# A change to a kernel

A Trainium2 kernel in Tile. Each change is traced through the code before it is run; then its result is given, and at the end why.

## The inputs

From the reference program:

~~~python
kernel_name = 'mk_flamingo_gated_d1_seqx_r4_d8d570'
~~~

The reference program's inputs, by name, type and shape:

~~~text
x: float32 [32, 256, 256]
ctx_1024: float32 [32, 77, 256]
mask_BxS2_if0: int32 [32, 77]
g_xattn: float32 [1]
g_ffn: float32 [1]
L0_xattn_W: float32 [256, 256]
L0_xattn_b: float32 [256]
L0_ffn_w_in: float32 [1024, 256]
L0_ffn_w_out: float32 [256, 512]
L0_ffn_w1: float32 [1024, 256]
L0_ffn_w2: float32 [8, 256, 512]
L0_ffn_wg: float32 [2, 256]
L0_ffn_we: float32 [8, 256]
L0_ffn_gb: float32 [2]
L0_ffn_eb: float32 [8]
~~~

## The kernel

This version passes the check below. Parts that the changes do not touch are left out, as marked.

~~~python
from contextlib import ExitStack
import concourse.bass as bass
import concourse.tile as tile
from concourse import mybir
from concourse._compat import with_exitstack
from concourse.masks import make_identity
F32 = mybir.dt.float32
I32 = mybir.dt.int32
AF = mybir.ActivationFunctionType
ALU = mybir.AluOpType
AX = mybir.AxisListType
P = 128
D = 256
NC_ = D // P
NH = 16
DH = D // NH
HB = P // DH
RG = 4
CH = 5
PR = 32 // DH
HW = 2
HID = 512
NM = HID // P
NE = 8
NG = 2
EPG = NE // NG
PAIRS = [(a, b) for a in range(EPG) for b in range(a + 1, EPG)]
NP = len(PAIRS)
NB = NG * NP
REC = HID + D + 4
BB = 2
EPS = 1e-5
AHEAD = 4
MASKED = -1.0e30
ALL_MASKED = -1.0e29
@with_exitstack
def kernel_body(
    ctx: ExitStack,
    tc: tile.TileContext,
    x: bass.AP,
    vd: bass.AP,
    kbd: bass.AP,
    mask: bass.AP,
    g_xattn: bass.AP,
    g_ffn: bass.AP,
    wT: bass.AP,
    b_o: bass.AP,
    w_inT: bass.AP,
    w1T: bass.AP,
    w_outT: bass.AP,
    w2T: bass.AP,
    wrT: bass.AP,
    b_r: bass.AP,
    bk: bass.AP,
    out: bass.AP,
):
    nc = tc.nc
    NBLK, SK = mask.shape[0], mask.shape[2]
    CR = vd.shape[1]
    PK = PR * SK
    TB = x.shape[0] // NBLK
    NT = TB // P
    QT = NT // BB
    NR = NG + NE
    NTOK = x.shape[0]
    LAG = NB * (P - 1) // P
    cpool = ctx.enter_context(tc.tile_pool(name="const", bufs=1))
    p1 = ctx.enter_context(tc.tile_pool(name="p1", bufs=1))
    p2 = ctx.enter_context(tc.tile_pool(name="p2", bufs=2))
    p3 = ctx.enter_context(tc.tile_pool(name="p3", bufs=3))
    p4 = ctx.enter_context(tc.tile_pool(name="p4", bufs=4))
    p5 = ctx.enter_context(tc.tile_pool(name="p5", bufs=5))
    ps_sc = ctx.enter_context(tc.tile_pool(name="ps_sc", bufs=1, space=bass.MemoryType.PSUM))
    ps = ctx.enter_context(tc.tile_pool(name="ps", bufs=4, space=bass.MemoryType.PSUM))
    def bank(name):
        return ps.tile([P, 512], F32, tag="ps", name=name)
    REG = NTOK + P
    EMPTY = NB // 2 * REG
    rows = tc.dram_tile([EMPTY + P, REC], F32, name="rows")
    puts = {}
    def put(ins, i):
        ins = ins.ins
        for group in ("put", "get"):
            tc.declare_no_dep(ins, group=group, reason="every record has rows of its own")
        tc.add_to_no_dep_group("put", ins)
        puts.setdefault(i, []).append(ins)
    def get(ins, i):
        ins = ins.ins
        needs = [p for k, v in puts.items() if k <= i for p in v]
        for p in needs:
            tc.add_manual_dep(
                ins, p.name,
                mybir.DependencyInfo(mybir.DependencyClass.Sync, mybir.DependencyReason.DATA),
                reason="its rows are among these",
            )
        tc.declare_no_dep(ins, group="put", keep=needs, reason="its rows were full before")
        tc.add_to_no_dep_group("get", ins)
    def done_with(ins):
        ins = ins.ins
        tc.declare_no_dep(ins, group="out", reason="every token has one row of out")
        tc.add_to_no_dep_group("out", ins)
    x_v = x.rearrange("(n t p) d -> n p t d", p=P, t=NT)
    def load(i):
        s = {"i": i}
        s["x"] = p2.tile([P, NT, D], F32, tag="x", name=f"x_{i}")
        for t in range(NT):
            nc.sync.dma_start(s["x"][:, t, :], x_v[i][:, t, :])
        s["kbd"] = p2.tile([P, BB, NC_, PR, SK], F32, tag="kbd", name=f"kbd_{i}")
        nc.sync.dma_start(s["kbd"].rearrange("p b c h k -> p b (c h k)"), kbd[i])
        s["mi"] = p2.tile([P, BB, SK], I32, tag="mi", name=f"mi_{i}")
        nc.sync.dma_start(s["mi"], mask[i].partition_broadcast(P))
        s["va"] = p2.tile([CR, BB, HW, CH, 2 * PR, DH], F32, tag="va", name=f"va_{i}")
        nc.sync.dma_start(s["va"].rearrange("p b w c a d -> p b (w c a d)"), vd[i])
        return s
    tgx = cpool.tile([P, 1], F32, tag="tgx", name="tgx")
    tgf = cpool.tile([P, 1], F32, tag="tgf", name="tgf")
    bo = cpool.tile([P, D], F32, tag="bo", name="bo")
    rb = cpool.tile([P, NR], F32, tag="rb", name="rb")
    wo_sb = cpool.tile([P, NC_, D], F32, tag="wo_sb", name="wo_sb")
    wr_sb = cpool.tile([P, NC_, P // NT], F32, tag="wr_sb", name="wr_sb")
    win_sb = cpool.tile([P, NC_, 2 * HID], F32, tag="win_sb", name="win_sb")
    w1_sb = cpool.tile([P, NC_, 2 * HID], F32, tag="w1_sb", name="w1_sb")
    wout_sb = cpool.tile([P, NM, D], F32, tag="wout_sb", name="wout_sb")
    w2_sb = cpool.tile([P, NM, NE * D], F32, tag="w2_sb", name="w2_sb")
    bks = cpool.tile([P, 5, NB], F32, tag="bks", name="bks")
    nc.scalar.dma_start(tgx, g_xattn.partition_broadcast(P))
    nc.scalar.dma_start(tgf, g_ffn.partition_broadcast(P))
    nc.scalar.dma_start(bo, b_o.partition_broadcast(P))
    nc.scalar.activation(tgx, tgx, AF.Tanh)
# ... lines 130 to 144 left out
    above = cpool.tile([P, P], F32, tag="above", name="above")
# ... lines 146 to 150 left out
    ones = cpool.tile([P, P], F32, tag="ones", name="ones")
    nc.gpsimd.memset(ones, 1.0)
    tok = cpool.tile([P, NTOK // P], I32, tag="tok", name="tok")
    nc.gpsimd.iota(tok, pattern=[[P, NTOK // P]], base=0, channel_multiplier=1)
    prow = cpool.tile([P, 1], F32, tag="prow", name="prow")
# ... lines 156 to 158 left out
    MAXS = LAG + NT + NB - 1
    slot = cpool.tile([P, MAXS], F32, tag="slot", name="slot")
    nc.gpsimd.iota(
        slot, pattern=[[1, MAXS]], base=0, channel_multiplier=0, allow_small_or_imprecise_dtypes=True
    )
    unit = cpool.tile([P, NB], F32, tag="unit", name="unit")
    nc.gpsimd.memset(unit, 1.0)
    cnt0 = p2.tile([P, NB], F32, tag="cnt", name="cnt_init")
    nc.gpsimd.memset(cnt0, 0.0)
    done0 = p2.tile([P, NB], F32, tag="done", name="done_init")
    nc.gpsimd.memset(done0, 0.0)
    none = cpool.tile([P, REC], F32, tag="none", name="none")
# ... lines 171 to 174 left out
    ident = cpool.tile([P, P], F32, tag="ident", name="ident")
    make_identity(nc, ident)
    nhalf = cpool.tile([P, NT], F32, tag="nhalf", name="nhalf")
    nc.gpsimd.memset(nhalf, -0.5)
    cmask = cpool.tile([P, QT, SK], F32, tag="cmask", name="cmask")
# ... lines 180 to 185 left out
    for k in range(2):
        ws = cpool.tile([P, NH, SK + 1], F32, tag=f"ws{k}", name=f"ws{k}")
        nc.gpsimd.memset(ws[:, :, SK : SK + 1], ALL_MASKED)
        wss.append(ws)
    low = cpool.tile([P, EPG, EPG], F32, tag="low", name="low")
# ... lines 191 to 195 left out
    def stats(st, src, t):
        bn = p3.tile([P, 6], F32, tag="bn", name="bn")
        nc.vector.bn_stats(bn, src)
        nc.vector.bn_aggr(st[:, t, :], bn)
    def rstd_of(var, name):
        n = var.shape[-1]
        ve = p3.tile([P, n], F32, tag=f"ve{n}", name=f"ve_{name}")
        nc.vector.tensor_scalar_add(ve, var, EPS)
        rs = p3.tile([P, n], F32, tag=f"rs{n}", name=f"rs_{name}")
        nc.gpsimd.tensor_tensor(rs, ve, nhalf[:, :n], ALU.pow)
        return rs
    def norm(src, mean, rs):
        xn = p3.tile([P, D], F32, tag="xn", name="xn")
        nc.vector.tensor_scalar(xn, src, mean, rs, ALU.subtract, ALU.mult)
        return xn
    def turn(tiles, dst, t):
        n = len(tiles)
        pt = bank("pt")[:, : NC_ * n * P]
        for c in range(NC_):
            for k, xn in enumerate(tiles):
                nc.tensor.transpose(
                    pt[:, (c * n + k) * P : (c * n + k + 1) * P], xn[:, c * P : (c + 1) * P], ident
                )
        nc.scalar.copy(
            dst[:, :, t * P : (t + n) * P], pt.rearrange("p (c q) -> p c q", c=NC_)
        )
    def first_stats(s, t):
        if t == 0:
            s["st"] = p2.tile([P, NT, 2], F32, tag="st", name=f"st_{s['i']}")
        stats(s["st"], s["x"][:, t, :], t)
        if t + 1 == NT:
            s["rs"] = rstd_of(s["st"][:, :, 1], f"a{s['i']}")
    def bias(s):
        i = s["i"]
        pad = p1.tile([P, BB, SK], F32, tag="pad", name=f"pad_{i}")
        nc.vector.tensor_scalar(pad, s["mi"], 1.0, MASKED, ALU.is_equal, ALU.mult)
        s["mb"] = p2.tile([P, BB, QT, SK], F32, tag="mb", name=f"mb_{i}")
        for b in range(BB):
            nc.vector.tensor_tensor(
                s["mb"][:, b], cmask, pad[:, b].unsqueeze(1).to_broadcast([P, QT, SK]), ALU.add
            )
    def normed(s, t):
        s["xq"] = [
            norm(s["x"][:, k, :], s["st"][:, k, 0:1], s["rs"][:, k : k + 1]) for k in (t, t + 1)
        ]
        for k in (t, t + 1):
            nc.gpsimd.tensor_tensor(s["x"][:, k, :], s["x"][:, k, :], bo, ALU.add)
    def queries(s, t):
        if t == 0:
            s["qT"] = p1.tile([P, NC_, TB], F32, tag="qT", name=f"qT_{s['i']}")
        turn(s.pop("xq"), s["qT"], t)
    def scores(s, t):
        i, b = s["i"], t // QT
        sc = ps_sc.tile([P, RG, 512], F32, tag="sc", name=f"sc_{i}_{t}")
        for c in range(NC_):
            for g in range(RG):
                rows_ = slice(g * 32, (g + 1) * 32)
                nc.tensor.matmul(
                    sc[:, g, c * PK : (c + 1) * PK],
                    lhsT=s["qT"][rows_, c, t * P : (t + 1) * P],
                    rhs=s["kbd"][rows_, b, c].rearrange("p h k -> p (h k)"),
                    start=True,
                    stop=True,
                )
        s["sc", t] = sc
    def masked(s, t):
        ws = wss[(s["i"] * NT + t) % len(wss)]
        nc.vector.tensor_tensor(
            ws[:, :, :SK].rearrange("p (g h) k -> p g h k", g=RG),
            s.pop(("sc", t))[:, :, : NC_ * PK].rearrange("p g (h k) -> p g h k", k=SK),
            s["mb"][:, t // QT, t % QT, :].unsqueeze(1).unsqueeze(1)
            .to_broadcast([P, RG, NH // RG, SK]),
            ALU.add,
        )
        s["ws", t] = ws
    def largest(s, t):
        i = s["i"]
        mx = p2.tile([P, NH], F32, tag="mx", name=f"mx_{i}_{t}")
        nc.vector.tensor_reduce(mx, s["ws", t], AX.X, ALU.max)
        nc.vector.tensor_scalar_mul(mx, mx, -(DH**-0.5))
        s["mx", t] = mx
        s["pr", t] = p2.tile([P, NH, SK], F32, tag="pr", name=f"pr_{i}_{t}")
        s["rc", t] = p2.tile([P, NH], F32, tag="rc", name=f"rc_{i}_{t}")
    def exps(s, t, heads):
        for h in heads:
            nc.scalar.activation(
                s["pr", t][:, h, :], s["ws", t][:, h, :SK], AF.Exp,
                bias=s["mx", t][:, h : h + 1], scale=DH**-0.5,
                accum_out=s["rc", t][:, h : h + 1],
            )
    def divided(s, t):
        pr, rc = s["pr", t], s.pop(("rc", t))
        nc.vector.reciprocal(rc, rc)
        nc.vector.tensor_tensor(
            pr, pr, rc.unsqueeze(2).to_broadcast([P, NH, SK]), ALU.mult
        )
    def transposed(s, t):
        i = s["i"]
        pr = s.pop(("pr", t)).rearrange("p h k -> p (h k)")
        aT = p2.tile([CR, HW * CH, P], F32, tag="aT", name=f"aT_{i}_{t}")
        for r0 in range(0, HW * CH, 4):
            n = min(4, HW * CH - r0)
            pt = bank(f"ptr_{i}_{t}_{r0}")
            for r in range(r0, r0 + n):
                row = r // CH * HB * SK + min(r % CH * CR, HB * SK - CR)
                nc.tensor.transpose(
                    pt[:CR, (r - r0) * P : (r - r0 + 1) * P], pr[:, row : row + CR], ident
                )
            nc.scalar.copy(
                aT[:, r0 : r0 + n, :].rearrange("k r q -> k (r q)"), pt[:CR, : n * P]
            )
        s["aT", t] = aT
    parts = sorted(
        (k - (q * PK // CR), q, k)
        for q in range(HB // PR)
        for k in range(CH)
        if k * CR < (q + 1) * PK and (k + 1) * CR > q * PK
    )
    def weighted(s, t):
        i, b = s["i"], t // QT
        vT = bank(f"vT_{i}_{t}")
        aT = s.pop(("aT", t))
        for w in range(HW):
            for n, q, k in parts:
                at = (q - k * CR // PK) * PR
                nc.tensor.matmul(
                    vT[q * PR * DH : (q + 1) * PR * DH, w * P : (w + 1) * P],
                    lhsT=s["va"][:, b, w, k, at : at + PR, :].rearrange("p a d -> p (a d)"),
                    rhs=aT[:, w * CH + k, :],
                    start=(n == 0),
                    stop=(k + 1) * CR >= (q + 1) * PK,
                    tile_position=(0, q * PR * DH),
                )
        oT = p2.tile([P, D], F32, tag="oT", name=f"oT_{i}_{t}")
        nc.scalar.copy(oT, vT[:, :D])
        s["oT", t] = oT
    def o_proj(s, t):
        i = s["i"]
        oT = s.pop(("oT", t))
        po = bank(f"po_{i}_{t}")
        for w in range(HW):
            nc.tensor.matmul(
                po[:, :D],
                lhsT=oT[:, w * P : (w + 1) * P],
                rhs=wo_sb[:, w, :],
                start=(w == 0),
                stop=(w == HW - 1),
            )
        s["po", t] = po
    def residual(s, t):
        i = s["i"]
        if t == 0:
            s["x1"] = p2.tile([P, NT, D], F32, tag="x1", name=f"x1_{i}")
            s["st2"] = p2.tile([P, NT, 2], F32, tag="st2", name=f"st2_{i}")
        x1 = s["x1"][:, t, :]
        nc.vector.scalar_tensor_tensor(
            x1, s.pop(("po", t))[:, :D], tgx, s["x"][:, t, :], ALU.mult, ALU.add
        )
        st2 = s["st2"]
        stats(st2, x1, t)
        s["rs2", t] = rstd_of(st2[:, t, 1:2], f"f{i}_{t}")
    def normed2(s, t):
        s["xn", t] = norm(s["x1"][:, t, :], s["st2"][:, t, 0:1], s.pop(("rs2", t)))
    def keep(s, t):
        if t == 0:
            s["xT"] = p2.tile([P, NC_, TB], F32, tag="xT", name=f"xT_{s['i']}")
        turn([s.pop(("xn", t))], s["xT"], t)
    def logits(s):
        i = s["i"]
        RW = P // NT
        plT = bank(f"plT_{i}")
        for c in range(NC_):
            for t in range(NT):
                nc.tensor.matmul(
                    plT[t * RW : (t + 1) * RW, :P],
                    lhsT=wr_sb[:, c, :],
                    rhs=s["xT"][:, c, t * P : (t + 1) * P],
                    start=(c == 0),
                    stop=(c == NC_ - 1),
                    tile_position=(0, t * RW),
                )
        lT = p2.tile([P, P], F32, tag="lT", name=f"lT_{i}")
        nc.scalar.copy(lT, plT[:, :P])
        s["lT"] = lT
    def choice(s):
        i = s["i"]
        RW = P // NT
        pl = bank(f"pl_{i}")
        nc.tensor.transpose(pl[:, :P], s.pop("lT"), ident)
        yield
        def small(tag, *shape):
            return p2.tile([P, NT, *shape], F32, tag=tag, name=f"{tag}_{i}")
        V = nc.vector
        lg = small("lg", NR)
        V.tensor_tensor(
            lg,
            pl[:, :P].rearrange("p (t r) -> p t r", r=RW)[:, :, :NR],
            rb.unsqueeze(1).to_broadcast([P, NT, NR]),
            ALU.add,
        )
        V.tensor_scalar_max(lg, lg, -3.0e38)
# ... lines 397 to 470 left out
        V.tensor_reduce(s["wab"], wt, AX.X, ALU.add)
    def places(s):
        V = nc.vector
# ... lines 474 to 481 left out
        pos = p2.tile([P, NT, NB], F32, tag="pos", name=f"pos_{i}")
        for t in range(NT):
            V.tensor_tensor(pos[:, t, :], rank[:, t, :], state["cnt"], ALU.add)
            cnt = p2.tile([P, NB], F32, tag="cnt", name=f"cnt_{i}_{t}")
# ... lines 486 to 492 left out
        posf = p2.tile([P, NT, 1], F32, tag="posf", name=f"posf_{i}")
        V.tensor_reduce(posf, pos, AX.X, ALU.add)
        s["pos"] = p2.tile([P, NT, 1], I32, tag="posi", name=f"posi_{i}")
        V.tensor_copy(s["pos"], posf)
    def listing(out_, name, i, n, total, last):
        V = nc.vector
        def small(tag, *shape, dt=F32):
            pool = p2 if tag == "item" else p1
            return pool.tile([P, *shape], dt, tag=f"{tag}{n}", name=f"{tag}_{name}")
# ... lines 502 to 512 left out
        before = small("before", NB)
# ... lines 514 to 526 left out
        at = small("at", n, NB)
# ... lines 528 to 532 left out
        def take(j, values):
            V.tensor_tensor(other, mine, values, ALU.mult)
            V.tensor_reduce(got[:, :, j : j + 1], other, AX.X, ALU.add)
# ... lines 536 to 547 left out
        if last:
# ... lines 549 to 553 left out
            V.tensor_tensor(end, to, end, ALU.is_ge)
            V.tensor_tensor(to, to, bks[:, 3, :], ALU.mult)
            V.tensor_tensor(to, to, bks[:, 0, :], ALU.add)
            V.scalar_tensor_tensor(to, end, float(NB * REG), to, ALU.mult, ALU.add)
            toi = small("toi", NB, dt=I32)
            V.tensor_copy(toi, to)
            for b in range(NB):
                put(nc.gpsimd.indirect_dma_start(
                    out=rows,
                    out_offset=bass.IndirectOffsetOnAxis(ap=toi[:, b : b + 1], axis=0),
                    in_=none,
                    in_offset=None,
                    bounds_check=EMPTY - 1,
                    oob_is_err=False,
                ), -1)
        if not last:
            add = small("add", NB)
            V.tensor_reduce(add, mine.rearrange("p s b -> p b s"), AX.X, ALU.add)
            done = p2.tile([P, NB], F32, tag="done", name=f"done_{name}")
            V.tensor_tensor(done, state["done"], add, ALU.add)
            state["done"] = done
        out_.extend((f"{name}_{k}", item, k, i) for k in range(n))
    def dense(s):
        i = s["i"]
        s["g"] = p1.tile([P, NM, TB], F32, tag="gT", name=f"gT_{i}")
        for m in range(NM):
            ab = []
            for half in range(2):
                ab.append(bank(f"ph_{i}_{m}_{half}"))
                f0 = half * HID + m * P
                for c in range(NC_):
                    nc.tensor.matmul(
                        ab[half][:, :TB],
                        lhsT=win_sb[:, c, f0 : f0 + P],
                        rhs=s["xT"][:, c, :],
                        start=(c == 0),
                        stop=(c == NC_ - 1),
                    )
                yield True
                if half == 0:
                    sa = p2.tile([P, TB], F32, tag="sa", name=f"sa_{i}_{m}")
                    nc.scalar.activation(sa, ab[0][:, :TB], AF.Tanh, scale=0.5)
                else:
                    nc.vector.scalar_tensor_tensor(
                        sa, sa, 1.0, ab[0][:, :TB], ALU.add, ALU.mult
                    )
                    nc.vector.tensor_tensor(s["g"][:, m, :], sa, ab[1][:, :TB], ALU.mult)
                yield
        for t in range(NT):
            ab = []
            for half in range(2):
                ab.append(bank(f"pr_{i}_{t}_{half}"))
                for c in range(NC_):
                    nc.tensor.matmul(
                        ab[half],
                        lhsT=s["xT"][:, c, t * P : (t + 1) * P],
                        rhs=w1_sb[:, c, half * HID : (half + 1) * HID],
                        start=(c == 0),
                        stop=(c == NC_ - 1),
                    )
                yield True
                if half == 0:
                    sa = p2.tile([P, HID], F32, tag="sa", name=f"sr_{i}_{t}")
                    nc.scalar.activation(sa, ab[0], AF.Tanh, scale=0.5)
                    rec = p3.tile([P, REC], F32, tag="rec", name=f"rec_{i}_{t}")
                    nc.gpsimd.tensor_copy(rec[:, HID + D : HID + D + 2], s["wab"][:, t, :])
                    nc.gpsimd.tensor_copy(
                        rec[:, HID + D + 2 : HID + D + 3].bitcast(I32),
                        tok[:, i * NT + t : i * NT + t + 1],
                    )
                    nc.gpsimd.memset(rec[:, HID + D + 3 : REC], 0.0)
                else:
                    nc.vector.scalar_tensor_tensor(sa, sa, 1.0, ab[0], ALU.add, ALU.mult)
                    nc.vector.tensor_tensor(rec[:, 0:HID], sa, ab[1], ALU.mult)
                yield
            py = bank(f"pys_{i}_{t}")
            for m in range(NM):
                nc.tensor.matmul(
                    py[:, :D],
                    lhsT=s["g"][:, m, t * P : (t + 1) * P],
                    rhs=wout_sb[:, m, :],
                    start=(m == 0),
                    stop=(m == NM - 1),
                )
            yield True
            nc.vector.scalar_tensor_tensor(
                rec[:, HID : HID + D], py[:, :D], tgf, s["x1"][:, t, :], ALU.mult, ALU.add
            )
            put(nc.gpsimd.indirect_dma_start(
                out=rows,
                out_offset=bass.IndirectOffsetOnAxis(ap=s["pos"][:, t, :], axis=0),
                in_=rec,
                in_offset=None,
            ), i)
            yield
    def pair_tile(one):
        name, item, k, i = one
        r = p5.tile([P, REC], F32, tag="r", name=f"r_{name}")
        first = nc.sync.value_load(item[0:1, k, 0:1], min_val=0, max_val=EMPTY)
        get(nc.sync.dma_start(r, rows[bass.ds(first, P), :]), i)
        yield
        e_at = [
            nc.tensor.value_load(item[0:1, k, 1 + j : 2 + j], min_val=0, max_val=(NE - 1) * D)
            for j in range(2)
        ]
        yield
        ids = r[:, HID + D + 2 : HID + D + 3].bitcast(I32)
        pt = bank(f"hp_{name}")
        for m in range(NM):
            nc.tensor.transpose(pt[:, m * P : (m + 1) * P], r[:, m * P : (m + 1) * P], ident)
        hT = p2.tile([P, NM, P], F32, tag="hT", name=f"hT_{name}")
        nc.scalar.copy(hT.rearrange("p m q -> p (m q)"), pt)
        yield
        py = bank(f"py_{name}")
        for j in range(2):
            for m in range(NM):
                nc.tensor.matmul(
                    py[:, j * D : (j + 1) * D],
                    lhsT=hT[:, m, :],
                    rhs=w2_sb[:, m, bass.ds(e_at[j], D)],
                    start=(m == 0),
                    stop=(m == NM - 1),
                )
            yield
        acc = p3.tile([P, D], F32, tag="acc", name=f"acc_{name}")
        src = r[:, HID : HID + D]
        for j in range(2):
            nc.vector.scalar_tensor_tensor(
                acc,
                py[:, j * D : (j + 1) * D],
                r[:, HID + D + j : HID + D + j + 1],
                src,
                ALU.mult,
                ALU.add,
            )
            src = acc
        done_with(nc.gpsimd.indirect_dma_start(
            out=out,
            out_offset=bass.IndirectOffsetOnAxis(ap=ids, axis=0),
            in_=acc,
            in_offset=None,
            bounds_check=NTOK - 1,
            oob_is_err=False,
        ))
    def pair_tiles(gens):
        if gens:
            next(gens[0])
        for k, g in enumerate(gens):
            if k + AHEAD < len(gens):
                next(gens[k + AHEAD])
            if k + 1 < len(gens):
                next(gens[k + 1])
            next(g)
            yield True
            yield
            next(g)
            yield True
            next(g, None)
            if k + 2 < len(gens):
                next(gens[k + 2])
            yield
    def units(s, queue):
        gens = [pair_tile(k) for k in queue]
        for k, half in enumerate(dense(s)):
            if k == 4 * NM:
                for g in gens[:AHEAD]:
                    next(g)
            if k + 1 == 4 * NM + 6 * NT:
                for g in gens[:2]:
                    next(g)
            yield half
        yield from pair_tiles(gens)
    lens, begins, n_done = [0], [0], 0
    for i in range(NBLK):
        begins.append(begins[-1] + 2 * NM + 3 * NT + 2 * lens[i])
        n = max(NT * (i + 1) - LAG - n_done, 0) if i + 1 < NBLK else 0
        lens.append(n)
        n_done += n
    n_rest = NBLK * NT + NB - 1 - n_done
    events = []
    def at(place, fn, pe=False):
        events.append((place + 0.5 * pe, len(events), fn))
    def steps(gen, *places_, pe=()):
        for k, place in enumerate(places_):
            at(place, lambda: next(gen, None), pe=k in pe)
    blocks, queues, rest = {0: first, 1: second}, {0: []}, []
    def tile_events(b, t, e):
        at(e, lambda: scores(blocks[b], t), pe=True)
        at(e + 1, lambda: masked(blocks[b], t))
        at(e + 2, lambda: largest(blocks[b], t))
        for k in range(4):
            at(e + 3 + k / 2, lambda k=k: exps(blocks[b], t, range(k * 4, k * 4 + 4)))
        at(e + 5.2, lambda: divided(blocks[b], t))
        at(e + 8, lambda: transposed(blocks[b], t), pe=True)
        at(e + 10, lambda: weighted(blocks[b], t), pe=True)
        at(e + 11, lambda: o_proj(blocks[b], t), pe=True)
        at(e + 12, lambda: residual(blocks[b], t))
        at(e + 14, lambda: normed2(blocks[b], t))
        at(e + 15, lambda: keep(blocks[b], t), pe=True)
    def start_choice(b):
        blocks[b]["choice"] = choice(blocks[b])
        next(blocks[b]["choice"])
    def start_places(b):
        blocks[b]["places"] = places(blocks[b])
        next(blocks[b]["places"])
    def start_listing(b):
        s, last = blocks[b], b + 1 == NBLK
        queues[b + 1] = []
        s["listing"] = listing(
            rest if last else queues[b + 1], "last" if last else f"q{b}",
            NBLK if last else b, n_rest if last else lens[b + 1], s["cnt"], last,
        )
    def go(b, what):
        next(blocks[b][what], None)
    for b in range(NBLK):
        e = begins[b]
        gap = 3 if b < 2 else (e - begins[b - 1]) / NT
        s0 = e - 17 - (NT - 1) * gap
        if b >= 2:
            at(begins[b - 2] - 3, lambda b=b: blocks.update({b: load(b)}))
        for t in range(NT):
            at(s0 - 9 + t, lambda b=b, t=t: first_stats(blocks[b], t))
        at(s0 - 5, lambda b=b: bias(blocks[b]))
        for k, t in enumerate(range(0, NT, 2)):
            at(s0 - 4 + 2 * k, lambda b=b, t=t: normed(blocks[b], t))
            at(s0 - 4 + 2 * k, lambda b=b, t=t: queries(blocks[b], t), pe=True)
        for t in range(NT):
            tile_events(b, t, s0 + t * gap)
        at(e - 1, lambda b=b: logits(blocks[b]), pe=True)
        at(e, lambda b=b: start_choice(b), pe=True)
        for k in (1, 2, 3.5):
            at(e + k, lambda b=b: go(b, "choice"))
        at(e + 4, lambda b=b: start_places(b), pe=True)
        for k in (5, 6):
            at(e + k, lambda b=b: go(b, "places"))
        if b + 1 == NBLK or lens[b + 1]:
            at(e + 7, lambda b=b: start_listing(b))
            for k in range(5):
                at(e + 7 + k, lambda b=b: go(b, "listing"))
    events.sort(key=lambda v: v[:2])
    def due(place):
        while events and events[0][0] <= place:
            events.pop(0)[2]()
    with tc.manual_schedule(
        engines={
# ... lines 799 to 801 left out
    ):
        due(-0.5)
        now = 0
        for b in range(NBLK):
            for half in units(blocks[b], queues.get(b, [])):
                if half:
                    due(now)
                else:
                    due(now + 0.5)
                    now += 1
        assert not events
        gens = [pair_tile(k) for k in rest]
        for g in gens[:AHEAD]:
# ... lines 815 to 817 left out
        for _ in pair_tiles(gens):
# ... lines 819 to 822 left out
):
# ... lines 824 to 828 left out
    B, SQ, _ = x.shape
    SK = ctx.shape[1]
    NBLK = B // BB
    grouped = ctx.reshape(NBLK, BB, SK, D)
    heads = [
        c * HB + g * PR + a
        for w in range(HW) for g in (2 * w, 2 * w + 1) for c in range(NC_) for a in range(PR)
    ]
    CR = -(-HB * SK // CH)
# ... lines 838 to 879 left out
    for name, a in ins.items():
        a = np.ascontiguousarray(a)
        arrays[f"in_{name}"] = a
        args.append(
            nc.dram_tensor(f"in_{name}", a.shape, mybir.dt.from_np(a.dtype), kind="ExternalInput").ap()
        )
    res = nc.dram_tensor("out_0", (B * SQ, D), F32, kind="ExternalOutput").ap()
# ... lines 887 to 891 left out
~~~

## The check

Each version is built for the chip and then run in the instruction-level simulator with its race detector on. The run must end, and the outputs must be finite and agree with the reference within bounds. A version can fail by a data race, a semaphore race, a deadlock, NaN or inf, wrong values, a read of memory that it has not written, or a refusal by the build. The simulator fills memory that was never written with NaN and refuses most reads of bytes that still belong to an earlier tile. Tile gives a tile its slot at its first write; tiles of one tag take their slots in the order in which the code first writes them, while other ready work may be reordered; a deadlock over slots is found when the kernel is built. The race detector takes semaphore waits and drains, with what follows from them, as order. Queue order serves between TensorE's matmuls and transposes, except in the row-tile case below; on another engine it does not order a compute instruction's write after an earlier compute instruction's read, whatever the distance. It also counts as data races, when nothing orders them, two engines on one PSUM bank and 32-partition quadrant, reads included; two matmuls from different row tiles of one tiling mode into one bank and quadrant; and two Pool instructions in which different Q7 cores both read or both write the same 16 partitions, the cores being counted from each operand's start partition. A wait on an engine's compute instruction covers its earlier compute instructions. Most reads of SBUF or PSUM bytes last written under another tensor's name are refused, padding included.

## Change 1, to the kernel above

~~~diff
--- before.py
+++ after.py
@@ -33,6 +33,30 @@
 AHEAD = 4
 MASKED = -1.0e30
 ALL_MASKED = -1.0e29
+PLACES = {
+    "s0": (8, 17, 17, 17, 17, 17),
+    "gap": (3, 3, 5, 5, 5.5, 7),
+    "stats": (-9, -9, -9, -9, -9, -9), "stats_gap": (1, 1, 1, 1, 1, 1),
+    "bias": (-5, -5, -5, -5, -5, -5),
+    "normed": (-4, -4, -4, -4, -4, -4), "normed_gap": (2, 2, 2, 2, 2, 2),
+    "queries": (-4, -4, -4, -4, -4, -4), "queries_copy": (0, 0, 0, 0, 0, 0),
+    "scores": (0, 0, 0, 0, 0, 0),
+    "masked": (1, 1, 1, 1, 1, 1), "largest": (2, 2, 2, 2, 2, 2),
+    "exps": (3, 3, 3, 3, 3, 3), "exps_gap": (0.5, 0.5, 0.5, 0.5, 0.5, 0.5),
+    "divided": (5.2, 5.2, 5.2, 5.2, 5.2, 5.2),
+    "transposed": (8, 8, 8, 8, 8, 8), "aT": (0, 0, 0, 0, 0, 0),
+    "weighted": (10, 10, 10, 10, 10, 10), "oT": (0, 0, 0, 0, 0, 0),
+    "o_proj": (11, 11, 11, 11, 11, 11),
+    "residual": (12, 12, 12, 12, 12, 12), "stats2": (12, 12, 12, 12, 12, 12),
+    "normed2": (14, 14, 14, 14, 14, 14),
+    "keep": (15, 15, 15, 15, 15, 15), "xT": (0, 0, 0, 0, 0, 0),
+    "logits": (11, -1, -1, -1, -1, -1), "lT": (0, 0, 0, 0, 0, 0),
+    "choice": (12, 0, 0, 0, 0, 0), "choice1": (13, 1, 1, 1, 1, 1), "choice2": (14, 2, 2, 2, 2, 2),
+    "choice3": (14.5, 3.5, 3.5, 3.5, 3.5, 3.5),
+    "places": (15, 4, 4, 4, 4, 4), "places1": (16, 5, 5, 5, 5, 5), "places2": (16, 6, 6, 6, 6, 6),
+    "listing": (7, 7, 7, 7, 7, 7), "listing_gap": (1, 1, 1, 1, 1, 1),
+    "load": (3, 3, 3, 3, 3, 3),
+}
 @with_exitstack
 def kernel_body(
     ctx: ExitStack,
@@ -216,7 +240,7 @@
                 nc.tensor.transpose(
                     pt[:, (c * n + k) * P : (c * n + k + 1) * P], xn[:, c * P : (c + 1) * P], ident
                 )
-        nc.scalar.copy(
+        return lambda: nc.scalar.copy(
             dst[:, :, t * P : (t + n) * P], pt.rearrange("p (c q) -> p c q", c=NC_)
         )
     def first_stats(s, t):
@@ -243,7 +267,7 @@
     def queries(s, t):
         if t == 0:
             s["qT"] = p1.tile([P, NC_, TB], F32, tag="qT", name=f"qT_{s['i']}")
-        turn(s.pop("xq"), s["qT"], t)
+        s["qT", t] = turn(s.pop("xq"), s["qT"], t)
     def scores(s, t):
         i, b = s["i"], t // QT
         sc = ps_sc.tile([P, RG, 512], F32, tag="sc", name=f"sc_{i}_{t}")
@@ -301,7 +325,7 @@
                 nc.tensor.transpose(
                     pt[:CR, (r - r0) * P : (r - r0 + 1) * P], pr[:, row : row + CR], ident
                 )
-            nc.scalar.copy(
+            s["aTc", t, r0 // 4] = lambda r0=r0, n=n, pt=pt: nc.scalar.copy(
                 aT[:, r0 : r0 + n, :].rearrange("k r q -> k (r q)"), pt[:CR, : n * P]
             )
         s["aT", t] = aT
@@ -326,8 +350,10 @@
                     stop=(k + 1) * CR >= (q + 1) * PK,
                     tile_position=(0, q * PR * DH),
                 )
-        oT = p2.tile([P, D], F32, tag="oT", name=f"oT_{i}_{t}")
-        nc.scalar.copy(oT, vT[:, :D])
+        s["vT", t] = vT
+    def gathered(s, t):
+        oT = p2.tile([P, D], F32, tag="oT", name=f"oT_{s['i']}_{t}")
+        nc.scalar.copy(oT, s.pop(("vT", t))[:, :D])
         s["oT", t] = oT
     def o_proj(s, t):
         i = s["i"]
@@ -351,15 +377,16 @@
         nc.vector.scalar_tensor_tensor(
             x1, s.pop(("po", t))[:, :D], tgx, s["x"][:, t, :], ALU.mult, ALU.add
         )
+    def stats2(s, t):
         st2 = s["st2"]
-        stats(st2, x1, t)
+        stats(st2, s["x1"][:, t, :], t)
         s["rs2", t] = rstd_of(st2[:, t, 1:2], f"f{i}_{t}")
     def normed2(s, t):
         s["xn", t] = norm(s["x1"][:, t, :], s["st2"][:, t, 0:1], s.pop(("rs2", t)))
     def keep(s, t):
         if t == 0:
             s["xT"] = p2.tile([P, NC_, TB], F32, tag="xT", name=f"xT_{s['i']}")
-        turn([s.pop(("xn", t))], s["xT"], t)
+        s["xT", t] = turn([s.pop(("xn", t))], s["xT"], t)
     def logits(s):
         i = s["i"]
         RW = P // NT
@@ -374,8 +401,10 @@
                     stop=(c == NC_ - 1),
                     tile_position=(0, t * RW),
                 )
-        lT = p2.tile([P, P], F32, tag="lT", name=f"lT_{i}")
-        nc.scalar.copy(lT, plT[:, :P])
+        s["plT"] = plT
+    def turned(s):
+        lT = p2.tile([P, P], F32, tag="lT", name=f"lT_{s['i']}")
+        nc.scalar.copy(lT, s.pop("plT")[:, :P])
         s["lT"] = lT
     def choice(s):
         i = s["i"]
@@ -573,79 +602,101 @@
             V.tensor_tensor(done, state["done"], add, ALU.add)
             state["done"] = done
         out_.extend((f"{name}_{k}", item, k, i) for k in range(n))
-    def dense(s):
+    def shared(s, t0, n):
         i = s["i"]
-        s["g"] = p1.tile([P, NM, TB], F32, tag="gT", name=f"gT_{i}")
+        if t0 == 0:
+            s["g"] = p1.tile([P, NM, TB], F32, tag="gT", name=f"gT_{i}")
+        cols = slice(t0 * P, (t0 + n) * P)
         for m in range(NM):
             ab = []
             for half in range(2):
-                ab.append(bank(f"ph_{i}_{m}_{half}"))
+                ab.append(bank(f"ph_{i}_{m}_{half}_{t0}"))
                 f0 = half * HID + m * P
                 for c in range(NC_):
                     nc.tensor.matmul(
-                        ab[half][:, :TB],
+                        ab[half][:, : n * P],
                         lhsT=win_sb[:, c, f0 : f0 + P],
-                        rhs=s["xT"][:, c, :],
+                        rhs=s["xT"][:, c, cols],
                         start=(c == 0),
                         stop=(c == NC_ - 1),
                     )
+                if n < NT and half == 0:
+                    continue
                 yield True
-                if half == 0:
-                    sa = p2.tile([P, TB], F32, tag="sa", name=f"sa_{i}_{m}")
-                    nc.scalar.activation(sa, ab[0][:, :TB], AF.Tanh, scale=0.5)
-                else:
+                if half == 0 or n < NT:
+                    sa = p2.tile([P, TB], F32, tag="sa", name=f"sa_{i}_{m}_{t0}")[:, : n * P]
+                    nc.scalar.activation(sa, ab[0][:, : n * P], AF.Tanh, scale=0.5)
+                if half == 1:
                     nc.vector.scalar_tensor_tensor(
-                        sa, sa, 1.0, ab[0][:, :TB], ALU.add, ALU.mult
+                        sa, sa, 1.0, ab[0][:, : n * P], ALU.add, ALU.mult
                     )
-                    nc.vector.tensor_tensor(s["g"][:, m, :], sa, ab[1][:, :TB], ALU.mult)
+                    nc.vector.tensor_tensor(s["g"][:, m, cols], sa, ab[1][:, : n * P], ALU.mult)
                 yield
-        for t in range(NT):
-            ab = []
-            for half in range(2):
-                ab.append(bank(f"pr_{i}_{t}_{half}"))
-                for c in range(NC_):
-                    nc.tensor.matmul(
-                        ab[half],
-                        lhsT=s["xT"][:, c, t * P : (t + 1) * P],
-                        rhs=w1_sb[:, c, half * HID : (half + 1) * HID],
-                        start=(c == 0),
-                        stop=(c == NC_ - 1),
-                    )
-                yield True
-                if half == 0:
-                    sa = p2.tile([P, HID], F32, tag="sa", name=f"sr_{i}_{t}")
-                    nc.scalar.activation(sa, ab[0], AF.Tanh, scale=0.5)
-                    rec = p3.tile([P, REC], F32, tag="rec", name=f"rec_{i}_{t}")
-                    nc.gpsimd.tensor_copy(rec[:, HID + D : HID + D + 2], s["wab"][:, t, :])
-                    nc.gpsimd.tensor_copy(
-                        rec[:, HID + D + 2 : HID + D + 3].bitcast(I32),
-                        tok[:, i * NT + t : i * NT + t + 1],
-                    )
-                    nc.gpsimd.memset(rec[:, HID + D + 3 : REC], 0.0)
-                else:
-                    nc.vector.scalar_tensor_tensor(sa, sa, 1.0, ab[0], ALU.add, ALU.mult)
-                    nc.vector.tensor_tensor(rec[:, 0:HID], sa, ab[1], ALU.mult)
-                yield
-            py = bank(f"pys_{i}_{t}")
-            for m in range(NM):
+    def routed(s, t):
+        i = s["i"]
+        ab = []
+        for half in range(2):
+            ab.append(bank(f"pr_{i}_{t}_{half}"))
+            for c in range(NC_):
                 nc.tensor.matmul(
-                    py[:, :D],
-                    lhsT=s["g"][:, m, t * P : (t + 1) * P],
-                    rhs=wout_sb[:, m, :],
-                    start=(m == 0),
-                    stop=(m == NM - 1),
+                    ab[half],
+                    lhsT=s["xT"][:, c, t * P : (t + 1) * P],
+                    rhs=w1_sb[:, c, half * HID : (half + 1) * HID],
+                    start=(c == 0),
+                    stop=(c == NC_ - 1),
                 )
             yield True
-            nc.vector.scalar_tensor_tensor(
-                rec[:, HID : HID + D], py[:, :D], tgf, s["x1"][:, t, :], ALU.mult, ALU.add
-            )
-            put(nc.gpsimd.indirect_dma_start(
-                out=rows,
-                out_offset=bass.IndirectOffsetOnAxis(ap=s["pos"][:, t, :], axis=0),
-                in_=rec,
-                in_offset=None,
-            ), i)
+            if half == 0:
+                sa = p2.tile([P, HID], F32, tag="sa", name=f"sr_{i}_{t}")
+                nc.scalar.activation(sa, ab[0], AF.Tanh, scale=0.5)
+            else:
+                rec = p4.tile([P, REC], F32, tag="rec", name=f"rec_{i}_{t}")
+                s["rec", t] = rec
+                nc.vector.scalar_tensor_tensor(sa, sa, 1.0, ab[0], ALU.add, ALU.mult)
+                nc.vector.tensor_tensor(rec[:, 0:HID], sa, ab[1], ALU.mult)
             yield
+    def sums(s, t):
+        i = s["i"]
+        rec = s.pop(("rec", t))
+        py = bank(f"pys_{i}_{t}")
+        for m in range(NM):
+            nc.tensor.matmul(
+                py[:, :D],
+                lhsT=s["g"][:, m, t * P : (t + 1) * P],
+                rhs=wout_sb[:, m, :],
+                start=(m == 0),
+                stop=(m == NM - 1),
+            )
+        yield True
+        nc.gpsimd.tensor_copy(rec[:, HID + D : HID + D + 2], s["wab"][:, t, :])
+        nc.gpsimd.tensor_copy(
+            rec[:, HID + D + 2 : HID + D + 3].bitcast(I32),
+            tok[:, i * NT + t : i * NT + t + 1],
+        )
+        nc.gpsimd.memset(rec[:, HID + D + 3 : REC], 0.0)
+        nc.vector.scalar_tensor_tensor(
+            rec[:, HID : HID + D], py[:, :D], tgf, s["x1"][:, t, :], ALU.mult, ALU.add
+        )
+        put(nc.gpsimd.indirect_dma_start(
+            out=rows,
+            out_offset=bass.IndirectOffsetOnAxis(ap=s["pos"][:, t, :], axis=0),
+            in_=rec,
+            in_offset=None,
+        ), i)
+        yield
+    def dense(s):
+        if s["i"] == 0:
+            for t0 in range(0, NT, QT):
+                yield from shared(s, t0, QT)
+                for t in range(t0, t0 + QT):
+                    yield from routed(s, t)
+            for t in range(NT):
+                yield from sums(s, t)
+            return
+        yield from shared(s, 0, NT)
+        for t in range(NT):
+            yield from routed(s, t)
+            yield from sums(s, t)
     def pair_tile(one):
         name, item, k, i = one
         r = p5.tile([P, REC], F32, tag="r", name=f"r_{name}")
@@ -737,19 +788,34 @@
         for k, place in enumerate(places_):
             at(place, lambda: next(gen, None), pe=k in pe)
     blocks, queues, rest = {0: first, 1: second}, {0: []}, []
+    def place(b, what):
+        return PLACES[what][min(b, 5)]
     def tile_events(b, t, e):
-        at(e, lambda: scores(blocks[b], t), pe=True)
-        at(e + 1, lambda: masked(blocks[b], t))
-        at(e + 2, lambda: largest(blocks[b], t))
+        def p(what):
+            return e + place(b, what)
+        at(p("scores"), lambda: scores(blocks[b], t), pe=True)
+        at(p("masked"), lambda: masked(blocks[b], t))
+        at(p("largest"), lambda: largest(blocks[b], t))
         for k in range(4):
-            at(e + 3 + k / 2, lambda k=k: exps(blocks[b], t, range(k * 4, k * 4 + 4)))
-        at(e + 5.2, lambda: divided(blocks[b], t))
-        at(e + 8, lambda: transposed(blocks[b], t), pe=True)
-        at(e + 10, lambda: weighted(blocks[b], t), pe=True)
-        at(e + 11, lambda: o_proj(blocks[b], t), pe=True)
-        at(e + 12, lambda: residual(blocks[b], t))
-        at(e + 14, lambda: normed2(blocks[b], t))
-        at(e + 15, lambda: keep(blocks[b], t), pe=True)
+            at(
+                p("exps") + k * place(b, "exps_gap"),
+                lambda k=k: exps(blocks[b], t, range(k * 4, k * 4 + 4)),
+            )
+        at(p("divided"), lambda: divided(blocks[b], t))
+        at(p("transposed"), lambda: transposed(blocks[b], t), pe=True)
+        for k in range(3):
+            at(
+                p("transposed") + 0.5 + place(b, "aT"),
+                lambda k=k: blocks[b].pop(("aTc", t, k))(),
+            )
+        at(p("weighted"), lambda: weighted(blocks[b], t), pe=True)
+        at(p("weighted") + 0.5 + place(b, "oT"), lambda: gathered(blocks[b], t))
+        at(p("o_proj"), lambda: o_proj(blocks[b], t), pe=True)
+        at(p("residual"), lambda: residual(blocks[b], t))
+        at(p("stats2"), lambda: stats2(blocks[b], t))
+        at(p("normed2"), lambda: normed2(blocks[b], t))
+        at(p("keep"), lambda: keep(blocks[b], t), pe=True)
+        at(p("keep") + 0.5 + place(b, "xT"), lambda: blocks[b].pop(("xT", t))())
     def start_choice(b):
         blocks[b]["choice"] = choice(blocks[b])
         next(blocks[b]["choice"])
@@ -767,29 +833,32 @@
         next(blocks[b][what], None)
     for b in range(NBLK):
         e = begins[b]
-        gap = 3 if b < 2 else (e - begins[b - 1]) / NT
-        s0 = e - 17 - (NT - 1) * gap
+        gap = place(b, "gap")
+        s0 = e - place(b, "s0") - (NT - 1) * gap
         if b >= 2:
-            at(begins[b - 2] - 3, lambda b=b: blocks.update({b: load(b)}))
+            at(begins[b - 2] - place(b, "load"), lambda b=b: blocks.update({b: load(b)}))
         for t in range(NT):
-            at(s0 - 9 + t, lambda b=b, t=t: first_stats(blocks[b], t))
-        at(s0 - 5, lambda b=b: bias(blocks[b]))
+            at(s0 + place(b, "stats") + t * place(b, "stats_gap"), lambda b=b, t=t: first_stats(blocks[b], t))
+        at(s0 + place(b, "bias"), lambda b=b: bias(blocks[b]))
         for k, t in enumerate(range(0, NT, 2)):
-            at(s0 - 4 + 2 * k, lambda b=b, t=t: normed(blocks[b], t))
-            at(s0 - 4 + 2 * k, lambda b=b, t=t: queries(blocks[b], t), pe=True)
+            at(s0 + place(b, "normed") + k * place(b, "normed_gap"), lambda b=b, t=t: normed(blocks[b], t))
+            q = s0 + place(b, "queries") + k * place(b, "normed_gap")
+            at(q, lambda b=b, t=t: queries(blocks[b], t), pe=True)
+            at(q + 0.5 + place(b, "queries_copy"), lambda b=b, t=t: blocks[b].pop(("qT", t))())
         for t in range(NT):
             tile_events(b, t, s0 + t * gap)
-        at(e - 1, lambda b=b: logits(blocks[b]), pe=True)
-        at(e, lambda b=b: start_choice(b), pe=True)
-        for k in (1, 2, 3.5):
-            at(e + k, lambda b=b: go(b, "choice"))
-        at(e + 4, lambda b=b: start_places(b), pe=True)
-        for k in (5, 6):
-            at(e + k, lambda b=b: go(b, "places"))
+        at(e + place(b, "logits"), lambda b=b: logits(blocks[b]), pe=True)
+        at(e + place(b, "logits") + 0.5 + place(b, "lT"), lambda b=b: turned(blocks[b]))
+        at(e + place(b, "choice"), lambda b=b: start_choice(b), pe=True)
+        for k in range(1, 4):
+            at(e + place(b, f"choice{k}"), lambda b=b: go(b, "choice"))
+        at(e + place(b, "places"), lambda b=b: start_places(b), pe=True)
+        for k in range(1, 3):
+            at(e + place(b, f"places{k}"), lambda b=b: go(b, "places"))
         if b + 1 == NBLK or lens[b + 1]:
-            at(e + 7, lambda b=b: start_listing(b))
+            at(e + place(b, "listing"), lambda b=b: start_listing(b))
             for k in range(5):
-                at(e + 7 + k, lambda b=b: go(b, "listing"))
+                at(e + place(b, "listing") + k * place(b, "listing_gap"), lambda b=b: go(b, "listing"))
     events.sort(key=lambda v: v[:2])
     def due(place):
         while events and events[0][0] <= place:
~~~

### Trace

**Step 1. Hunks in order.**
- `PLACES` is added: per-block positions, indexed by `min(b, 5)`.
- `turn` returns its ScalarE copy as a lambda. `queries` and `keep` store it under `("qT", t)` and `("xT", t)`.
- `transposed` stores its copies under `("aTc", t, k)`. All its `ps` banks are written before any copy.
- `weighted` is split, with `gathered` taking `oT`. `residual` is split, with `stats2` taking `st2` and `rs2`. `logits` is split, with `turned` taking `lT`.
- `dense` is split into `shared`, `routed` and `sums`. Block 0 runs token halves of `QT` tiles. `rec` moves from `p3` to `p4`.
- `tile_events` and the per-block loop take their places from the table. For block 0, `s0` becomes 8 and logits, choice and places move later.

**Step 2. Sizes.** A bank is `[P, 512]` and receives `ab[half][:, :TB]`, so NT is at most 4. NB = 12 and LAG = 12*127//128 = 11. With NT = 4, dense takes 2*4 + 3*4 = 20 places. `lens` runs 0, 0, 0, 1, 4, ... and `begins` runs 0, 20, 40, 60, 82, 110. The old gap `(e - begins[b - 1]) / NT` gives 5, 5, 5.5, 7 for b = 2..5, exactly the table's entries. So NT = 4 and QT = 2.

**Step 3. Does block 0 still yield 20 places?** `shared(s, t0, 2)` has `if n < NT and half == 0: continue`, so it gives one yield pair per m, which is 4. Two halves give 8, four `routed` calls give 8 and four `sums` calls give 4. The total is 20, and `begins[1] = 20` stands.

**Step 4. Deferred copies: does each run after its transposes and before its readers?** `keep` is placed at p + 0.5 through `pe=True`, and its copy at `p("keep") + 0.5 + 0`. The places are equal and the sort is by `v[:2]`, so the later index runs second. The same holds for `qT`, `aTc`, `gathered` and `turned`. `transposed` has r0 = 0, 4, 8, which makes three copies, and `range(3)` pops three. `o_proj` at 11.5 follows `gathered` at 10.5. The pairings agree.

**Step 5. Banks in `transposed`.** Three banks are now written before their copies, from 4 slots. In blocks with integer places the event sits at a half place and runs in `due(now + 0.5)`, after that place's readers of `ab` have been issued. With gap 5.5, block 4's tile 0 has e - 33.5 + 8 + 0.5 = e - 25, an integer, so it runs at a `yield True` with `ab[0]` live. The three transposed banks and `ab[0]` then fill the four slots. The VectorE read of `ab[0]` uses `sa` and an earlier matmul's result, not the transposes. No cycle appears in the printed lines.

**Step 6. Block 0: is `xT` written before `shared` reads it?** The writer is the lambda from `keep`, on columns `t * P : (t + 1) * P`. Now s0 = 0 - 8 - 3*3 = -17, so tile starts are -17, -14, -11, -8. Adding 15 + 0.5 puts the keeps and their copies at -1.5, 1.5, 4.5 and 7.5. In the old schedule s0 was -26, and tile 3's keep fell at -2 + 0.5 = -1.5, before everything in dense.

The reader comes from `due(-0.5)`, then `now = 0`, then `for half in units(...)`. The first resume of the generator enters `shared(s, 0, 2)` with `cols = slice(0, 256)`. It issues m = 0, half 0 with `rhs=s["xT"][:, c, cols]`. It continues without a yield and issues half 1, then reaches the first `yield True`.

Only events at places up to -0.5 have been issued by then, which means tile 0's copy alone. Columns 128..255 of both chunks are written by tile 1's copy at place 1.5. That copy is issued in `due(1.5)`, after the m = 0 and m = 1 matmuls.

**Step 7. Could dependency tracking rescue it?** The dependency is taken from trace order. A read traced before the write makes the write wait for the read, not the reverse. `xT_0` is the first tile of its tag in `p2`, with a slot opened by tile 0's copy, and nothing else writes columns 128..255 first. No memset of `xT` is printed. The matmuls for m = 0 and m = 1 therefore read bytes that were never written.

**Step 8. The second half, for comparison.** `shared(s, 2, 2)` begins at place 8, after four `shared` yield pairs (4) and two `routed` calls (4). Tile 3's copy at 7.5 is issued in `due(7.5)`, just before. Tile 2's copy at 4.5 is earlier still. This half closes. Only tile 1 comes too late: with tile 3 at 7.5 and a spacing of 3, it lands at 1.5, where -0.5 or less is needed.

**Step 9. Remaining places.** Logits at 11.5 follow tile 3's copy. `choice3` at 14.5 supplies `wab`. The last of the places events is at 16, and the first `sums` resumes after its `yield True` at now = 16, so `due(16)` has run `places2`. The interiors of `choice` and `places` are partly left out. `rec` in `p4` holds block 0's four records at once, one slot each. In `sums` the tail columns of `rec` are written before the put. Later blocks keep s0 = 17 and their old gaps, so their `xT` is complete at e - 1.5.

**Step 10. Weighing.** The certain fault is step 6: at the opening of block 0's dense work, half of the moving operand has no writer before the read. It occurs on every schedule, because trace order fixes it. The fill there is NaN, which would also spread into `ab`, `sa` and `g`. The unwritten read is met first, with NaN as its consequence. The bank pressure of step 5 is only a possibility and shows no cycle. The forecast is that the run is stopped for reading `xT_0` columns 128..255 before they were written.

Verdict before the run: it reads memory that it has not written, or goes out of bounds (chance of passing: 4 in 100).

### Result

The version deadlocked.

~~~text
DeadlockException: Deadlock detected!
Tile x_2_506 (needed by I-507, InstDMACopy from kernel.py::131) is waiting for a slot of tag 'x' of pool 'p2' (bufs=2); all of that tag's slots are held by x_0_100, x_1_119.
Tile pr_1_1_577 (needed by I-613, InstActivation from kernel.py::305) is waiting for a slot of tag 'pr' of pool 'p2' (bufs=2); all of that tag's slots are held by pr_0_3_416, pr_1_0_475.
Tile ptr_0_3_4_633 (needed by I-634, InstMatmult from kernel.py::325) is waiting for a slot of tag 'ps' of pool 'ps' (bufs=4); all of that tag's slots are held by ph_0_0_0_0_605, ph_0_0_1_0_608, po_0_2_624, ptr_0_3_0_628.
If the tiles on a line above must be live at the same time, raise bufs= for their tag or give some of them another tag.
  line 956, in kernel: with tile.TileContext(nc) as tc:
~~~

## Trying a fix

Block 0's `s0` of 8 starts tile 3 at -8. Block 2 starts at 8, so `first_stats(2, 0)` runs at -1, on `x_2`. That waits for `x_0_100`, whose last reader, `residual(0, 3)`, is at 4 behind it on VectorE. The other two lines form a ring: `pr_1_1`'s `Exp` (place 0) waits for `pr_0_3`, freed by the transposes at 0.5; they lack a `ps` bank. The two `ph` banks wait for the `Tanh` queued behind that `Exp`. Step 6's unwritten `xT` columns remain too. This repair puts tile 1's copy by -0.5, transposes before place 0 and block 2's statistics after the residual. `s0` 10 gives -0.5, -1.5 and a residual at 2; statistics at 2 to 3.5 follow by event index, before `normed` at 4.

~~~diff
--- before.py
+++ after.py
@@ -35,7 +35,7 @@
 ALL_MASKED = -1.0e29
 PLACES = {
-    "s0": (8, 17, 17, 17, 17, 17),
+    "s0": (10, 17, 17, 17, 17, 17),
     "gap": (3, 3, 5, 5, 5.5, 7),
-    "stats": (-9, -9, -9, -9, -9, -9), "stats_gap": (1, 1, 1, 1, 1, 1),
+    "stats": (-9, -9, -6, -9, -9, -9), "stats_gap": (1, 1, 0.5, 1, 1, 1),
     "bias": (-5, -5, -5, -5, -5, -5),
     "normed": (-4, -4, -4, -4, -4, -4), "normed_gap": (2, 2, 2, 2, 2, 2),
~~~

Each slot of `x`, `pr` and `qT` now has its last use queued before an instruction that blocks on it. Tile 1's `xT` copy lands exactly at -0.5, inside `due(-0.5)`, and tile 3's at 5.5, before place 8. The `ps` count peaks at four where three transposed banks meet one `po` or one dense bank. The left-out interiors of `choice` and `places` are the remaining risk, since not all their banks and readers are printed. Chance of passing: 82 in 100.

The patched version passed the check.

The run confirms that both edits together close the stall and the unwritten `xT` read; neither was tested alone, and the patched version was not run on a chip. "Each slot of `x`, `pr` and `qT`" is too wide: `load(2)` at -3 still blocks SyncE before the residual at 2, harmlessly. The patch cures the fault, giving up two of the nine places by which the change delayed block 0.

## Why change 1 failed

The rule is Tile's: a tile waits at its first write until a slot is released, and under this manual schedule the work queued behind that instruction on its engine waits too. A slot's last use must therefore not stand behind anything that needs the new tile.

Before the change block 0's tile 3 started at -17. Its transposes fell at -8.5 and its residual at -5, before the first `Exp` of `pr_1_1` at 0 and even before block 2's load at -3. After it, the other two banks of the message were held as well: `ptr_0_3_0` by a ScalarE copy at 0.5, queued behind that `Exp`, and `po_0_2` by `residual(0, 2)` at 1, which stands on VectorE behind block 2's statistics and behind the dense products that need the `Tanh`. The list of engines that the manual schedule keeps in order is in lines left out; the message fits ScalarE, VectorE and TensorE all being on it.

The second rule, which step 6 applies, is that a read traced before the write does not wait for it.

On a chip. The build stops while the instructions are being ordered, so no program exists and nothing reaches a chip.

The trace in hindsight. Step 5 went wrong. It asked about the `ps` banks only, chiefly for block 4, and closed with "No cycle appears in the printed lines". It assumed that readers already issued would run, without asking what stood before them on ScalarE and VectorE.

No step counted the `pr` slots across blocks 0 and 1, or set block 2's statistics against block 0's last residual. Step 9 noted that later blocks keep `s0` = 17, but not that they now overlap a block 0 that ends later.

Step 10 ranked the bank pressure as only a possibility, though a slot deadlock is found while building, before any read is simulated.

The arithmetic of step 6 holds: tile 1's `xT` copy came at 1.5, after the first `shared` matmuls. That fault was never reached by a run. The patched version lacks it, since the copy moves to -0.5, the last place that `due(-0.5)` still issues.

To carry over. When a schedule change moves one block against others that share a two-slot tag, list each slot's last use and the next tile's first write and first reader by place. Then check, on every engine's queue, whether that last use, or a PSUM bank that it needs, waits for work queued behind the new tile.
